# A change to a kernel

A Trainium2 kernel in Tile for eight cores. Each change is traced through the code before it is run; then its result is given, and at the end why.

## The inputs

From the reference program:

~~~python
kernel_name = 'mk_sandwich_d1_jaxref_r2_dba93c'
_drawn_inputs = setup_float32
def setup_float32(seed: int=0):
    np.random.seed(seed)
    _w = jnp.asarray
    def _L0_attn_setup():
        import math
        import jax, jax.numpy as jnp
        import numpy as np
        B, S, D, H = (2, 1024, 512, 16)
        HD = D // H
        key = jax.random.key(0)
        k1, k2, k3 = jax.random.split(key, 3)
        h = jax.random.normal(k1, (B, S, D), dtype=jnp.float32)
        Wqvk = jax.random.normal(k2, (D, 3 * D), dtype=jnp.float32) * (1.0 / math.sqrt(D))
        Wo = jax.random.normal(k3, (D, D), dtype=jnp.float32) * (1.0 / math.sqrt(D))
        return {'h': h, 'Wqvk': Wqvk, 'Wo': Wo}
    _L0_attn_in = _L0_attn_setup()
    def _L0_ffn_setup():
        import jax, jax.numpy as jnp
        import numpy as np
        B, S, D_MODEL, D_FF = (4, 1024, 512, 2048)
        def _quantum_transform(hidden, theta, w_real, w_imag):
            imag = w_imag * jnp.sin(theta + hidden * 0.1)
            quantum_phase = jnp.cos(theta) * w_real + jnp.sin(theta) * w_imag
            return hidden + quantum_phase * imag * 0.1
        key = jax.random.key(0)
        ks = jax.random.split(key, 8)
        return {'x': jax.random.normal(ks[0], (B, S, D_MODEL), dtype=jnp.float32), 'W1': jax.random.normal(ks[1], (D_MODEL, D_FF), dtype=jnp.float32) * (1.0 / np.sqrt(D_MODEL)), 'b1': jnp.zeros((D_FF,), dtype=jnp.float32), 'quantum_phases': jax.random.normal(ks[2], (D_FF,), dtype=jnp.float32) * (2.0 * np.pi), 'quantum_weights_real': jax.random.normal(ks[3], (D_FF,), dtype=jnp.float32) * 0.1, 'quantum_weights_imag': jax.random.normal(ks[4], (D_FF,), dtype=jnp.float32) * 0.1, 'W2': jax.random.normal(ks[5], (D_FF, D_MODEL), dtype=jnp.float32) * (1.0 / np.sqrt(D_FF)), 'b2': jnp.zeros((D_MODEL,), dtype=jnp.float32)}
    _L0_ffn_in = _L0_ffn_setup()
    _d = {'L0_attn_h': _L0_attn_in['h'], 'L0_attn_Wqvk': _L0_attn_in['Wqvk'], 'L0_attn_Wo': _L0_attn_in['Wo'], 'L0_ffn_W1': _L0_ffn_in['W1'], 'L0_ffn_b1': _L0_ffn_in['b1'], 'L0_ffn_quantum_phases': _L0_ffn_in['quantum_phases'], 'L0_ffn_quantum_weights_real': _L0_ffn_in['quantum_weights_real'], 'L0_ffn_quantum_weights_imag': _L0_ffn_in['quantum_weights_imag'], 'L0_ffn_W2': _L0_ffn_in['W2'], 'L0_ffn_b2': _L0_ffn_in['b2']}
    _x0 = _d['L0_attn_h']
    _d['L0_attn_h'] = jax.random.normal(jax.random.fold_in(jax.random.key(0), 1), (8, 1024, 512), dtype=_x0.dtype)
    del _x0
    return _d
def setup_float32(seed=0):
    import zlib
    import numpy as np
    out = dict(_drawn_inputs(seed))
    spreads = {'L0_ffn_b1': (0.0, 0.1), 'L0_ffn_b2': (0.0, 0.1)}
    factors = {'L0_ffn_quantum_phases': 8.0,
     'L0_ffn_quantum_weights_real': 39.4,
     'L0_ffn_quantum_weights_imag': 8.0}
    for name, (base, spread) in spreads.items():
        noise = np.random.default_rng([zlib.crc32(name.encode()), seed]).standard_normal(out[name].shape)
        drawn = base * np.exp(spread * noise) if base else spread * noise
        out[name] = jnp.asarray(drawn.astype(out[name].dtype))
    for name, factor in factors.items():
        out[name] = (out[name] * factor).astype(out[name].dtype)
    return out
def setup_inputs():
    return {k: jnp.asarray(v).astype(jnp.bfloat16) for k, v in setup_float32(0).items()}
~~~

## The kernel

This version passes the check below.

~~~python
import math
import concourse.bass as bass
import concourse.tile as tile
from concourse import mybir
from concourse.kernels.custom_comms.operand import get_peer_info
from concourse.libnrt import PhysicalAddress, logical_to_physical_core_id
BF = mybir.dt.bfloat16
F32 = mybir.dt.float32
F16 = mybir.dt.float16
ACT = mybir.ActivationFunctionType
ALU = mybir.AluOpType
S, D, H, HD, FF = 1024, 512, 16, 32, 2048
NT = S // 128
NK = D // 128
NF = FF // 128
EPS = 1e-5
SCALE = 1.0 / math.sqrt(D)
TWO_PI = 6.283185
I32, I16 = mybir.dt.int32, mybir.dt.int16
TURN = 65536.0
LIMIT = 60.0
def input_shard_spec():
    return {"L0_attn_h": (("core_a", "core_b", "hbm"), None, None)}
def kernel(tc, ins, outs):
    nc = tc.nc
    out = outs[0]
    x_d = ins["L0_attn_h"]
    with (
        tc.sbuf_pool(name="const", bufs=1) as cp,
        tc.sbuf_pool(name="act", bufs=1) as ap,
        tc.sbuf_pool(name="work", bufs=2) as wp,
        tc.sbuf_pool(name="small", bufs=6) as sp,
        tc.psum_pool(name="ps", bufs=1) as pp,
    ):
        E = mybir.EngineType
        x = ap.tile([128, NT, D], BF, name="x")
        xv = x_d[0].rearrange("(t p) d -> p t d", p=128)
        wq, wv, wk = (cp.tile([128, NK, D], BF, name=n) for n in ("wq", "wv", "wk"))
        wqv = ins["L0_attn_Wqvk"].rearrange("(k p) n -> p k n", p=128)
        wo = cp.tile([128, NK, D], BF, name="wo")
        w1 = cp.tile([128, NK, FF], BF, name="w1")
        w2 = cp.tile([128, NF, D], BF, name="w2")
        vecs = cp.tile([64, 128], BF, name="vecs")
        b2 = cp.tile([128, D], BF, name="b2")
        for t in range(4):
            (nc.sync, nc.scalar)[t % 2].dma_start(out=x[:, t, :], in_=xv[:, t, :])
        nc.sync.dma_start(out=wv[:], in_=wqv[:, :, D : 2 * D])
        nc.scalar.dma_start(out=wk[:], in_=wqv[:, :, 2 * D :])
        nc.sync.dma_start(out=wq[:], in_=wqv[:, :, 0:D])
        nc.sync.dma_start(out=x[:, 4:8, :], in_=xv[:, 4:8, :])
        for i, n in enumerate(
            ("L0_ffn_quantum_phases", "L0_ffn_quantum_weights_real", "L0_ffn_quantum_weights_imag", "L0_ffn_b1")
        ):
            nc.sync.dma_start(out=vecs[16 * i : 16 * i + 16, :], in_=ins[n].rearrange("(t p) -> t p", p=128))
        nc.sync.dma_start(out=wo[:], in_=ins["L0_attn_Wo"].rearrange("(k p) n -> p k n", p=128))
        nc.sync.dma_start(out=w1[:], in_=ins["L0_ffn_W1"].rearrange("(k p) n -> p k n", p=128))
        nc.sync.dma_start(out=w2[:], in_=ins["L0_ffn_W2"].rearrange("(k p) n -> p k n", p=128))
        nc.sync.dma_start(out=b2[:], in_=ins["L0_ffn_b2"][:].partition_broadcast(128))
        ident = cp.tile([128, 128], BF, name="ident")
        nc.vector.memset(ident[:], 1.0)
        nc.gpsimd.affine_select(
            out=ident[:], in_=ident[:], pattern=[[-1, 128]], compare_op=ALU.is_equal, fill=0.0, base=0, channel_multiplier=1
        )
        epst = cp.tile([128, 1], F32, name="epst")
        nc.vector.memset(epst[:], EPS)
        mhalf = cp.tile([128, 1], F32, name="mhalf")
        nc.vector.memset(mhalf[:], -0.5)
        v = ap.tile([128, NT, H, HD + 1], BF, name="v")
        nc.gpsimd.memset(v[:, :, :, HD : HD + 1], 1.0)
        rest = ap.tile([128, 4, D], BF, name="rest")
        nc.gpsimd.memset(rest[:], 0.0)
        o = ap.tile([128, NT, D], BF, name="o")
        warm = o[:, 0, :]
        nc.vector.memset(warm, 1.0)
        def mm_tile(dt=F32):
            t = pp.tile([128, 512], dt, name="mm", tag="mm", bufs=2)
            return t
        def low_half(i32):
            return i32.bitcast(I16).rearrange("p (n two) -> p n two", two=2)[:, :, 0]
        vt = cp.tile([128, 64], F32, name="vt")
        turns = cp.tile([128, 2, 16], F32, name="turns")
        amp = cp.tile([128, 16], F32, name="amp")
        ph, wr, wi, b1 = (vt[:, 16 * i : 16 * i + 16] for i in range(4))
        def consts():
            vt_ps = mm_tile(BF)
            nc.tensor.transpose(vt_ps[:, :64], vecs[:], ident[:64, :64])
            nc.vector.tensor_copy(vt[:], vt_ps[:, :64])
            for c in range(2):
                nc.vector.tensor_scalar(turns[:, c, :], ph, TURN / (2 * math.pi), c * TURN / 4, ALU.mult, ALU.add)
        def amplitudes():
            sc_i = cp.tile([128, 2, 16], I32, name="sc_i")
            nc.vector.tensor_copy(sc_i[:], turns[:])
            sc = cp.tile([128, 2, 16], F32, name="sc")
            sin = nc.scalar.activation(
                sc[:],
                low_half(sc_i[:].rearrange("p a b -> p (a b)")).rearrange("p (a b) -> p a b", a=2),
                ACT.Sin,
                scale=TWO_PI / TURN,
            )
            chain("sin", sin)
            tmp = cp.tile([128, 16], F32, name="tmp")
            nc.vector.tensor_mul(amp[:], sc[:, 1, :], wr)
            nc.vector.tensor_mul(tmp[:], sc[:, 0, :], wi)
            nc.vector.tensor_add(amp[:], amp[:], tmp[:])
            nc.vector.tensor_mul(amp[:], amp[:], wi)
            nc.vector.tensor_scalar(amp[:], amp[:], 0.1, None, ALU.mult)
        fill = []
        def add(cost, fn, label=None):
            fill.append((cost, fn, label))
        def capture(fn):
            at = len(fill)
            fn()
            items = fill[at:]
            del fill[at:]
            return items
        credit = [0.0]
        def run(budget):
            credit[0] += budget
            while fill and credit[0] > 0.5 * fill[0][0]:
                cost, fn, _ = fill.pop(0)
                fn()
                credit[0] -= cost
            if not fill:
                credit[0] = 0.0
        def need(label):
            while any(l == label for _, _, l in fill):
                fill.pop(0)[1]()
        def moments(src):
            st = sp.tile([128, 6], F32, name="st")
            nc.vector.bn_stats(st[:], src)
            mv = sp.tile([128, 2], F32, name="mv")
            nc.vector.bn_aggr(mv[:], st[:])
            return mv
        def stats(src):
            mv = moments(src)
            rs = sp.tile([128, 1], F32, name="rs")
            ve = sp.tile([128, 1], F32, name="ve")
            nc.gpsimd.tensor_scalar(ve[:], mv[:, 1:2], EPS, None, ALU.add)
            nc.gpsimd.tensor_tensor(rs[:], ve[:], mhalf[:], ALU.pow)
            return mv, rs
        def stats_sqrt(src):
            mv = moments(src)
            rs = sp.tile([128, 1], F32, name="rs")
            chain("sqrt", nc.scalar.activation(rs[:], mv[:, 1:2], ACT.Sqrt, bias=epst[:]))
            nc.vector.reciprocal(rs[:], rs[:])
            return mv, rs
        def normed(src, mv, rs, name, on_act=False):
            xn = wp.tile([128, D], BF, name=name, tag=name, bufs=2 if name == "yn" else 4)
            if on_act:
                nm = sp.tile([128, 1], F32, name="nm")
                nc.gpsimd.tensor_scalar(nm[:], mv[:, 0:1], rs[:], -1.0, ALU.mult, ALU.mult)
                nc.scalar.activation(xn[:], src, ACT.Identity, bias=nm[:], scale=rs[:])
            else:
                nc.vector.tensor_scalar(xn[:], src, mv[:, 0:1], rs[:], ALU.subtract, ALU.mult)
            return xn
        def transp(src, dst, on_act=False):
            ps = mm_tile(BF)
            for k in range(NK):
                nc.tensor.transpose(ps[:, k * 128 : k * 128 + 128], src[:, k * 128 : k * 128 + 128], ident[:])
            (nc.scalar.copy if on_act else nc.vector.tensor_copy)(dst, ps[:].rearrange("p (k n) -> p k n", k=NK))
        def matmuls(pairs, evac, label=None):
            def group():
                ps = mm_tile()
                for n, (lhsT, rhs) in enumerate(pairs):
                    nc.tensor.matmul(
                        ps[:], lhsT() if callable(lhsT) else lhsT, rhs, start=n == 0, stop=n == len(pairs) - 1
                    )
                evac(ps)
            add(265 * len(pairs), group, label)
        xnT = [ap.tile([128, NK, 512], BF, name=f"xnT{g}", tag=f"xnT{g}", bufs=1) for g in range(2)]
        qT = ap.tile([128, 4, S], BF, name="qT", tag="wide0", bufs=1)
        kT = ap.tile([128, 4, S], BF, name="kT", tag="wide1", bufs=1)
        def ln1(g):
            out = []
            for t in range(4):
                src = x[:, g * 4 + t, :]
                xn = normed(src, *(stats if g else stats_sqrt)(src), "xa")
                out.append(lambda xn=xn, t=t: transp(xn, xnT[g][:, :, t * 128 : t * 128 + 128], g == 0))
            return out
        top = cp.tile([128, 2, 4, 2], F32, name="top")
        def proj_qk(g, hg):
            c = hg * 128
            def evac(ps, n, dst):
                row = dst[:, hg, g * 512 : g * 512 + 512]
                (nc.scalar.copy if g == 0 and hg == 0 else nc.vector.tensor_copy)(row, ps[:])
                nc.vector.tensor_reduce(
                    out=top[:, n, hg, g : g + 1], in_=row, axis=mybir.AxisListType.X, op=ALU.max, apply_absolute_value=True
                )
            for n, (w, dst) in enumerate(((wk, kT), (wq, qT))):
                matmuls(
                    [(w[:, k, c : c + 128], xnT[g][:, k, :]) for k in range(NK)],
                    lambda ps, n=n, dst=dst: evac(ps, n, dst),
                    f"qk{g}{hg}",
                )
        def proj_v(g, t):
            matmuls(
                [(xnT[g][:, k, t * 128 : t * 128 + 128], wv[:, k, :]) for k in range(NK)],
                lambda ps: nc.scalar.copy(v[:, g * 4 + t, :, 0:HD], ps[:].rearrange("p (h e) -> p h e", h=H)),
                f"v{g}",
            )
        prev = {}
        def chain(kind, inst):
            if prev.get("kind", kind) != kind:
                prev["wall"] = prev["last"]
            if "wall" in prev:
                tc.add_manual_dep(
                    inst.ins,
                    prev["wall"].ins.name,
                    mybir.DependencyInfo(mybir.DependencyClass.NoSync, mybir.DependencyReason.DATA),
                    reason="few table switches",
                )
            prev["kind"], prev["last"] = kind, inst
        def scores(unit):
            n = len(unit)
            pt = wp.tile([128, 4, 512], BF, name="pt", tag="pt", bufs=6)
            pss = [pp.tile([128, 2, 512], F32, name="scp", tag="scp", bufs=3) for _ in range(2)]
            for c, (i, hg, tb) in enumerate(unit):
                for j in range(4):
                    nc.tensor.matmul(
                        pss[j // 2][:, j % 2, c * 128 : c * 128 + 128],
                        kT[32 * j : 32 * j + 32, hg, tb * 128 : tb * 128 + 128],
                        qT[32 * j : 32 * j + 32, hg, i * 128 : i * 128 + 128],
                        start=True,
                        stop=True,
                    )
            for half in range(2):
                ex = nc.scalar.activation(
                    pt[:, 2 * half : 2 * half + 2, : n * 128], pss[half][:, :, : n * 128], ACT.Exp, scale=SCALE
                )
                chain("exp", ex)
            for c, (i, hg, tb) in enumerate(unit):
                if i == tb:
                    dg = pt[:, :, c * 128 : c * 128 + 128]
                    nc.gpsimd.affine_select(
                        out=dg, in_=dg, pattern=[[0, 4], [1, 128]], compare_op=ALU.is_ge, fill=0.0, base=0, channel_multiplier=-1
                    )
            return pt
        def attn_out(part, where):
            po = mm_tile()
            m = len(part)
            for n, (i, hg) in enumerate(part):
                for j in range(4):
                    for tb in range(i + 1):
                        pt, c = where[i, hg, tb]
                        nc.tensor.matmul(
                            po[:, n * 132 + j * 33 : n * 132 + j * 33 + 33],
                            pt[:, j, c * 128 : c * 128 + 128],
                            v[:, tb, hg * 4 + j, :],
                            start=tb == 0,
                            stop=tb == i,
                        )
            pv = po[:, : m * 132].rearrange("p (n h e) -> p n h e", n=m, h=4)
            rc = sp.tile([128, m, 4], F32, name="rc", tag=f"rc{m}")
            nc.vector.reciprocal(rc[:], pv[:, :, :, HD])
            i, hg = part[0]
            if m == 1 or part[1][1] == hg:
                dst = o[:, i : i + m, hg * 128 : hg * 128 + 128].rearrange("p n (h e) -> p n h e", h=4)
            else:
                dst = o[:, i, hg * 128 : (hg + m) * 128].rearrange("p (n h e) -> p n h e", n=m, h=4)
            nc.vector.tensor_mul(dst, pv[:, :, :, 0:HD], rc[:].unsqueeze(3).broadcast_to([128, m, 4, HD]))
        def attention(triples, before, budget, after):
            where = {}
            late = []
            pts = []
            count = {}
            for u in range(0, len(triples) + 8, 4):
                unit = triples[u : u + 4]
                if unit:
                    for tr in unit:
                        before(*tr)
                    pts.append(scores(unit))
                    for c, tr in enumerate(unit):
                        where[tr] = (pts[-1], c)
                    late.append([(i, hg) for i, hg, tb in unit if i == tb])
                if u >= 8:
                    done = late.pop(0)
                    while done:
                        m = 1
                        if len(done) > 1 and (done[1][0] == done[0][0]) != (done[1][1] == done[0][1]):
                            m = 2
                        part, done = done[:m], done[m:]
                        need(f"v{part[-1][0] // 4}")
                        attn_out(part, where)
                        for i, _ in part:
                            count[i] = count.get(i, 0) + 1
                            if count[i] == 4:
                                after(i, pts[u // 4 - 1 :])
                run(budget(unit))
        def range_check():
            best = cp.tile([128, 2, 4], F32, name="best")
            nc.vector.tensor_tensor(best[:], top[:, :, :, 0], top[:, :, :, 1], ALU.max)
            prod = cp.tile([128, 4], F32, name="prod")
            nc.vector.tensor_mul(prod[:], best[:, 0, :], best[:, 1, :])
            nc.vector.tensor_scalar(prod[:], prod[:], 1e30, None, ALU.min)
            pm = cp.tile([128, 4, 4], BF, name="pm")
            for j in range(4):
                nc.vector.tensor_scalar(pm[:, j, :], prod[:], heads[:, j : j + 1], None, ALU.mult)
            box.append(pm)
        box = []
        def range_flag():
            pm = box[0]
            ps = mm_tile()
            nc.tensor.matmul(ps[0:1, :16], v[:, 0, 0, HD : HD + 1], pm[:].rearrange("p a b -> p (a b)"), start=True, stop=True)
            big = cp.tile([1, 1], F32, name="big")
            nc.vector.reduce_max(out=big[:], in_=ps[0:1, :16], axis=mybir.AxisListType.X)
            flag = cp.tile([1, 1], I32, name="flag")
            nc.vector.tensor_scalar(flag[:], big[:], LIMIT / SCALE, None, ALU.is_gt)
            regs.append(nc.values_load(flag[:], min_val=0, max_val=1))
        regs = []
        future = cp.tile([128, 15 * 128], BF, name="future")
        heads = cp.tile([128, 4], F32, name="heads")
        def masks():
            nc.gpsimd.memset(heads[:], 1.0)
            nc.gpsimd.affine_select(
                out=heads[:], in_=heads[:], pattern=[[-32, 4]], compare_op=ALU.is_ge, fill=0.0, base=0, channel_multiplier=1
            )
            nc.gpsimd.affine_select(
                out=heads[:], in_=heads[:], pattern=[[32, 4]], compare_op=ALU.is_ge, fill=0.0, base=31, channel_multiplier=-1
            )
        slow = cp.tile([128, 3, S], BF, name="slow")
        slow_q = cp.tile([128, 128], BF, name="slow_q")
        def exact():
            nc.gpsimd.memset(future[:], -3e38)
            nc.gpsimd.affine_select(
                out=future[:],
                in_=future[:],
                pattern=[[1, 15 * 128]],
                compare_op=ALU.is_gt,
                fill=0.0,
                base=-896,
                channel_multiplier=-1,
            )
            sc = pp.tile([128, 2, 512], F32, name="scp", tag="scp", bufs=3)
            po = mm_tile()
            flat = sc[:].rearrange("p a b -> p (a b)")
            p, pT, ks = slow[:, 0, :], slow[:, 1, :], slow[:, 2, :]
            pw = po[:].bitcast(BF)
            with tc.For_i(0, NT) as i, tc.For_i(0, 4) as hg:
                nc.vector.tensor_copy(
                    slow_q[:], qT[:, bass.ds(hg, 1), bass.ds(i * 128, 128)].rearrange("p a b -> p (a b)")
                )
                nc.vector.tensor_copy(ks, kT[:, bass.ds(hg, 1), :].rearrange("p a b -> p (a b)"))
                for j in range(4):
                    rows = slice(32 * j, 32 * j + 32)
                    for g in range(2):
                        nc.tensor.matmul(
                            sc[:, g, :], slow_q[rows, :], ks[rows, g * 512 : g * 512 + 512], start=True, stop=False
                        )
                        nc.tensor.matmul(
                            sc[:, g, :], ident[:], future[:, bass.ds(i * -128 + 896 + g * 512, 512)], start=False, stop=True
                        )
                    mx = sp.tile([128, 1], F32, name="mx", tag="mx", bufs=1)
                    nc.vector.reduce_max(out=mx[:], in_=flat, axis=mybir.AxisListType.X)
                    nc.vector.tensor_scalar(mx[:], mx[:], -SCALE, None, ALU.mult)
                    nc.scalar.activation(p, flat, ACT.Exp, bias=mx[:], scale=SCALE)
                    for tb in range(NT):
                        nc.tensor.transpose(pw[:, tb * 128 : tb * 128 + 128], p[:, tb * 128 : tb * 128 + 128], ident[:])
                    nc.vector.tensor_copy(pT, pw)
                    for tb in range(NT):
                        vv = v[:, tb, bass.ds(hg * 4 + j, 1), :].rearrange("p a b -> p (a b)")
                        nc.tensor.matmul(
                            po[:, : HD + 1], pT[:, tb * 128 : tb * 128 + 128], vv, start=tb == 0, stop=tb == NT - 1
                        )
                    rc = sp.tile([128, 1], F32, name="rcs", tag="rcs", bufs=1)
                    nc.vector.reciprocal(rc[:], po[:, HD : HD + 1])
                    nc.vector.tensor_scalar(
                        o[:, bass.ds(i, 1), bass.ds(hg * 128 + j * 32, 32)].rearrange("p a b -> p (a b)"),
                        po[:, :HD],
                        rc[:],
                        None,
                        ALU.mult,
                    )
            nc.vector.tensor_copy(rest[:], o[:, 4:8, :])
            nc.vector.memset(qT[:], 0.0)
            nc.vector.memset(v[:, :, :, 0:HD], 0.0)
        def guard(live):
            with tc.If(regs[0] != 0, preferred_fallthrough_block=False):
                exact()
                for pt in live:
                    nc.vector.memset(pt[:], 1.0)
        x1 = mine = x
        x1nT = [ap.tile([128, NK, 512], BF, name=f"x1nT{g}", tag=f"xnT{1 + g}", bufs=1) for g in range(2)]
        def post_attn(i):
            box = []
            def tr():
                box.append(wp.tile([128, NK, 128], BF, name="oT"))
                transp(o[:, i, :], box[0][:], i == 7)
            def fin(ps):
                y = wp.tile([128, D], BF, name="y")
                (nc.scalar.copy if i == 7 else nc.vector.tensor_copy)(y[:], ps[:])
                fill.insert(min(len(fill), 1), (0, lambda: norm(y), None))
            def norm(y):
                yn = normed(y[:], *stats(y[:]), "yn")
                (nc.vector if i == 7 else nc.gpsimd).tensor_add(x1[:, i, :], yn[:], x[:, i, :])
                box.append(normed(x1[:, i, :], *stats(x1[:, i, :]), "xn"))
            mms = [(lambda k=k: box[0][:, k, :], wo[:, k, :]) for k in range(NK)]
            return (
                [(280, tr, None)],
                capture(lambda: matmuls(mms, fin)),
                [(280, lambda: transp(box[1], x1nT[i // 4][:, :, (i % 4) * 128 : (i % 4) * 128 + 128], i >= 4), None)],
            )
        wide = [
            [ap.tile([128, 8, 512], BF, name=f"hb{g}_{c}", tag=f"wide{c + 2 - 2 * g}", bufs=1) for c in range(2)]
            for g in range(2)
        ]
        hb = [[wide[g][f // 8][:, f % 8, :] for f in range(NF)] for g in range(2)]
        rr = [[ap.tile([128, 512], I32, name=f"rr{f}", tag=f"rr{f % 8}", bufs=2) for f in range(NF)] for g in range(2)]
        def ffn1(g, f):
            def evac(ps):
                if f < 12 if g == 0 else f % 4 == 3:
                    nc.vector.tensor_scalar(hb[g][f], ps[:], b1[:, f : f + 1], None, ALU.add)
                else:
                    nc.scalar.activation(hb[g][f], ps[:], ACT.Identity, bias=b1[:, f : f + 1])
                nc.gpsimd.tensor_scalar(
                    rr[g][f][:], hb[g][f], 0.1 * TURN / (2 * math.pi), turns[:, 0, f : f + 1], ALU.mult, ALU.add
                )
            matmuls([(w1[:, k, f * 128 : f * 128 + 128], x1nT[g][:, k, :]) for k in range(NK)], evac, f"ffn1{g}{f // 8}")
        def ffn_act(g, f):
            s = wp.tile([128, 512], BF, name="s", tag="s", bufs=3)
            sin = nc.scalar.activation(s[:], low_half(rr[g][f][:]), ACT.Sin, scale=TWO_PI / TURN)
            chain("sin", sin)
            nc.vector.tensor_scalar(s[:], s[:], amp[:, f : f + 1], None, ALU.mult)
            nc.vector.tensor_add(hb[g][f], s[:], hb[g][f])
            nc.vector.tensor_scalar(hb[g][f], hb[g][f], 0.0, None, ALU.max)
        acc = {}
        def ffn2(i, f0, f1):
            g, t = divmod(i, 4)
            if f0 == 0:
                acc[i] = mm_tile() if i == 3 else pp.tile([128, 512], F32, name="acc", tag="scp", bufs=3)
            ps = acc[i][:]
            for f in range(f0, f1):
                nc.tensor.matmul(
                    ps, hb[g][f][:, t * 128 : t * 128 + 128], w2[:, f, :], start=f == 0, stop=f == NF - 1
                )
            if f1 == NF:
                y = wp.tile([128, D], BF, name="y")
                nc.vector.tensor_add(y[:], ps, b2[:])
                yn = normed(y[:], *(stats_sqrt if i >= 4 else stats)(y[:]), "yn")
                nc.vector.tensor_add(mine[:, i, :], yn[:], x1[:, i, :])
                gather(i)
        every = [nc.dram_tensor(f"every{i}", [8, 128, D], BF) for i in range(NT)]
        ov = out.rearrange("b (t p) d -> p b t d", p=128)
        def gather(i):
            for arm in tc.SwitchCoreId([E.Pool, E.SP], n=512):
                rank = arm.logical % 8
                base = arm.logical - rank
                def pa_of(r):
                    return PhysicalAddress.from_phys(logical_to_physical_core_id(base + r, arm.node_id_4), node_id=arm.node_id_4)
                root = pa_of(0)
                if rank == 0:
                    if i == 0:
                        cc.wait_entry_barrier(synchronizes=[])
                    nc.sync.dma_start(out=ov[:, 0, i, :], in_=mine[:, i, :])
                    inc = sum(get_peer_info(pa_of(r), root).peer_dma_mask.bit_count() for r in range(1, 8))
                    cc.wait_inc(cc.sems[i], inc, acquire=[every[i][:]])
                    nc.sync.dma_start(
                        out=out[1:8, i * 128 : i * 128 + 128, :].rearrange("b t d -> b (t d)"),
                        in_=every[i][1:8].rearrange("b t d -> b (t d)"),
                    )
                else:
                    info = get_peer_info(arm.pa, root)
                    cc.remote_dma(
                        every[i][rank],
                        mine[:, i, :],
                        remote_sem=cc.sems[i],
                        pid=root.pnc,
                        routing_id=root.rid,
                        dma_engine_mask=info.peer_dma_mask,
                    )
        with (
            tc.collective(replica_groups=[list(range(8))], shared_outs=[e[:] for e in every], sems=NT) as cc,
            tc.manual_schedule(engines={E.PE}),
        ):
            ps = mm_tile()
            for _ in range(9):
                nc.tensor.matmul(ps[:], warm[:, :128], warm, start=True, stop=True)
            turn = ln1(0)
            turn[0]()
            for t in range(4):
                if t < 3:
                    turn[t + 1]()
                proj_v(0, t)
                run(1e9)
            proj_qk(0, 0)
            run(1e9)
            junk = sp.tile([128, 1], F32, name="junk", tag="mx", bufs=1)
            chain("exp", nc.scalar.activation(junk[:], epst[:], ACT.Exp))
            turn = ln1(1)
            with tc.block(schedule_with_timeline_sim=True):
                masks()
                proj_qk(0, 1)
                for fn in turn:
                    add(280, fn)
                proj_qk(0, 2)
                proj_qk(0, 3)
                add(60, consts)
                for hg in range(4):
                    proj_qk(1, hg)
                for t in range(4):
                    if t == 2:
                        add(20, range_check, "v1")
                    proj_v(1, t)
                add(20, range_flag, "v1")
                norms = {}
                def before(i, hg, tb):
                    need(f"qk{i // 4}{hg}")
                def after(i, live):
                    if i == 3:
                        need("v1")
                        guard(live)
                        post = [post_attn(n) for n in range(4)]
                        fill.extend(post[0][0])
                        for n in range(4):
                            if n < 3:
                                fill.extend(post[n + 1][0])
                            fill.extend(post[n][1])
                            add(300, lambda: None)
                        for n in range(4):
                            add(700, lambda: None)
                            fill.extend(post[n][2])
                        for f in range(NF):
                            ffn1(0, f)
                    elif i > 3:
                        nc.vector.tensor_add(o[:, i, :], o[:, i, :], rest[:, i - 4, :])
                        tr, mm, norms[i] = post_attn(i)
                        fill[2:2] = tr
                        fill[4:4] = mm
                triples = [(i, hg, tb) for hg in range(4) for i in range(4) for tb in range(i + 1)]
                triples += [(i, hg, tb) for i in range(4, NT) for hg in range(4) for tb in range(i + 1)]
                attention(triples, before, lambda unit: 1500 if unit and unit[0][0] < 4 else 950, after)
                run(1e9)
                amplitudes()
                for f in range(NF):
                    ffn_act(0, f)
            for f in range(0, NF, 4):
                for i in range(4):
                    ffn2(i, f, f + 4)
                    if f == 8 and i < 3:
                        norms[4 + i][0][1]()
                    if f == 12 and i == 0:
                        norms[7][0][1]()
            for f in range(NF):
                ffn1(1, f)
            run(1e9)
            for f in range(NF):
                ffn_act(1, f)
            for i in range(4, 8):
                ffn2(i, 0, NF)
~~~

## The check

Each version is built for the chip and then run in the instruction-level simulator with its race detector on. The run must end, and the outputs must be finite and agree with the reference within bounds. A version can fail by a data race, a semaphore race, a deadlock, NaN or inf, wrong values, a read of memory that it has not written, or a refusal by the build. The simulator fills memory that was never written with NaN and refuses most reads of bytes that still belong to an earlier tile. Tile gives a tile its slot at its first write; tiles of one tag take their slots in the order in which the code first writes them, while other ready work may be reordered; a deadlock over slots is found when the kernel is built.

## Change 1, to the kernel above

~~~diff
--- before.py
+++ after.py
@@ -67,8 +67,6 @@
         nc.vector.memset(mhalf[:], -0.5)
         v = ap.tile([128, NT, H, HD + 1], BF, name="v")
         nc.gpsimd.memset(v[:, :, :, HD : HD + 1], 1.0)
-        rest = ap.tile([128, 4, D], BF, name="rest")
-        nc.gpsimd.memset(rest[:], 0.0)
         o = ap.tile([128, NT, D], BF, name="o")
         warm = o[:, 0, :]
         nc.vector.memset(warm, 1.0)
@@ -196,7 +194,7 @@
             matmuls(
                 [(xnT[g][:, k, t * 128 : t * 128 + 128], wv[:, k, :]) for k in range(NK)],
                 lambda ps: nc.scalar.copy(v[:, g * 4 + t, :, 0:HD], ps[:].rearrange("p (h e) -> p h e", h=H)),
-                f"v{g}",
+                f"v{g * 4 + t}",
             )
         prev = {}
         def chain(kind, inst):
@@ -279,31 +277,35 @@
                         if len(done) > 1 and (done[1][0] == done[0][0]) != (done[1][1] == done[0][1]):
                             m = 2
                         part, done = done[:m], done[m:]
-                        need(f"v{part[-1][0] // 4}")
+                        need(f"v{part[-1][0]}")
                         attn_out(part, where)
                         for i, _ in part:
                             count[i] = count.get(i, 0) + 1
                             if count[i] == 4:
-                                after(i, pts[u // 4 - 1 :])
+                                after(i)
                 run(budget(unit))
-        def range_check():
-            best = cp.tile([128, 2, 4], F32, name="best")
-            nc.vector.tensor_tensor(best[:], top[:, :, :, 0], top[:, :, :, 1], ALU.max)
-            prod = cp.tile([128, 4], F32, name="prod")
+        def range_check(g):
+            best = top[:, :, :, 0]
+            if g:
+                both = cp.tile([128, 2, 4], F32, name="both")
+                nc.vector.tensor_tensor(both[:], top[:, :, :, 0], top[:, :, :, 1], ALU.max)
+                best = both[:]
+            prod = cp.tile([128, 4], F32, name=f"prod{g}")
             nc.vector.tensor_mul(prod[:], best[:, 0, :], best[:, 1, :])
             nc.vector.tensor_scalar(prod[:], prod[:], 1e30, None, ALU.min)
-            pm = cp.tile([128, 4, 4], BF, name="pm")
+            pm = cp.tile([128, 4, 4], BF, name=f"pm{g}")
             for j in range(4):
                 nc.vector.tensor_scalar(pm[:, j, :], prod[:], heads[:, j : j + 1], None, ALU.mult)
-            box.append(pm)
-        box = []
-        def range_flag():
-            pm = box[0]
+            pms.append(pm)
+        pms = []
+        def range_flag(g):
             ps = mm_tile()
-            nc.tensor.matmul(ps[0:1, :16], v[:, 0, 0, HD : HD + 1], pm[:].rearrange("p a b -> p (a b)"), start=True, stop=True)
-            big = cp.tile([1, 1], F32, name="big")
+            nc.tensor.matmul(
+                ps[0:1, :16], v[:, 0, 0, HD : HD + 1], pms[g][:].rearrange("p a b -> p (a b)"), start=True, stop=True
+            )
+            big = cp.tile([1, 1], F32, name=f"big{g}")
             nc.vector.reduce_max(out=big[:], in_=ps[0:1, :16], axis=mybir.AxisListType.X)
-            flag = cp.tile([1, 1], I32, name="flag")
+            flag = cp.tile([1, 1], I32, name=f"flag{g}")
             nc.vector.tensor_scalar(flag[:], big[:], LIMIT / SCALE, None, ALU.is_gt)
             regs.append(nc.values_load(flag[:], min_val=0, max_val=1))
         regs = []
@@ -319,7 +321,9 @@
             )
         slow = cp.tile([128, 3, S], BF, name="slow")
         slow_q = cp.tile([128, 128], BF, name="slow_q")
-        def exact():
+        def exact(g):
+            n = (g + 1) * 512
+            nt = n // 128
             nc.gpsimd.memset(future[:], -3e38)
             nc.gpsimd.affine_select(
                 out=future[:],
@@ -332,34 +336,34 @@
             )
             sc = pp.tile([128, 2, 512], F32, name="scp", tag="scp", bufs=3)
             po = mm_tile()
-            flat = sc[:].rearrange("p a b -> p (a b)")
-            p, pT, ks = slow[:, 0, :], slow[:, 1, :], slow[:, 2, :]
-            pw = po[:].bitcast(BF)
-            with tc.For_i(0, NT) as i, tc.For_i(0, 4) as hg:
+            flat = sc[:].rearrange("p a b -> p (a b)")[:, :n]
+            p, pT, ks = slow[:, 0, :n], slow[:, 1, :n], slow[:, 2, :n]
+            pw = po[:].bitcast(BF)[:, :n]
+            with tc.For_i(4 * g, 4 * g + 4) as i, tc.For_i(0, 4) as hg:
                 nc.vector.tensor_copy(
                     slow_q[:], qT[:, bass.ds(hg, 1), bass.ds(i * 128, 128)].rearrange("p a b -> p (a b)")
                 )
-                nc.vector.tensor_copy(ks, kT[:, bass.ds(hg, 1), :].rearrange("p a b -> p (a b)"))
+                nc.vector.tensor_copy(ks, kT[:, bass.ds(hg, 1), :n].rearrange("p a b -> p (a b)"))
                 for j in range(4):
                     rows = slice(32 * j, 32 * j + 32)
-                    for g in range(2):
+                    for c in range(g + 1):
                         nc.tensor.matmul(
-                            sc[:, g, :], slow_q[rows, :], ks[rows, g * 512 : g * 512 + 512], start=True, stop=False
+                            sc[:, c, :], slow_q[rows, :], ks[rows, c * 512 : c * 512 + 512], start=True, stop=False
                         )
                         nc.tensor.matmul(
-                            sc[:, g, :], ident[:], future[:, bass.ds(i * -128 + 896 + g * 512, 512)], start=False, stop=True
+                            sc[:, c, :], ident[:], future[:, bass.ds(i * -128 + 896 + c * 512, 512)], start=False, stop=True
                         )
                     mx = sp.tile([128, 1], F32, name="mx", tag="mx", bufs=1)
                     nc.vector.reduce_max(out=mx[:], in_=flat, axis=mybir.AxisListType.X)
                     nc.vector.tensor_scalar(mx[:], mx[:], -SCALE, None, ALU.mult)
                     nc.scalar.activation(p, flat, ACT.Exp, bias=mx[:], scale=SCALE)
-                    for tb in range(NT):
+                    for tb in range(nt):
                         nc.tensor.transpose(pw[:, tb * 128 : tb * 128 + 128], p[:, tb * 128 : tb * 128 + 128], ident[:])
                     nc.vector.tensor_copy(pT, pw)
-                    for tb in range(NT):
+                    for tb in range(nt):
                         vv = v[:, tb, bass.ds(hg * 4 + j, 1), :].rearrange("p a b -> p (a b)")
                         nc.tensor.matmul(
-                            po[:, : HD + 1], pT[:, tb * 128 : tb * 128 + 128], vv, start=tb == 0, stop=tb == NT - 1
+                            po[:, : HD + 1], pT[:, tb * 128 : tb * 128 + 128], vv, start=tb == 0, stop=tb == nt - 1
                         )
                     rc = sp.tile([128, 1], F32, name="rcs", tag="rcs", bufs=1)
                     nc.vector.reciprocal(rc[:], po[:, HD : HD + 1])
@@ -370,16 +374,11 @@
                         None,
                         ALU.mult,
                     )
-            nc.vector.tensor_copy(rest[:], o[:, 4:8, :])
-            nc.vector.memset(qT[:], 0.0)
-            nc.vector.memset(v[:, :, :, 0:HD], 0.0)
-        def guard(live):
-            with tc.If(regs[0] != 0, preferred_fallthrough_block=False):
-                exact()
-                for pt in live:
-                    nc.vector.memset(pt[:], 1.0)
+        def guard(g):
+            with tc.If(regs[g] != 0, preferred_fallthrough_block=False):
+                exact(g)
         x1 = mine = x
-        x1nT = [ap.tile([128, NK, 512], BF, name=f"x1nT{g}", tag=f"xnT{1 + g}", bufs=1) for g in range(2)]
+        x1nT = [ap.tile([128, NK, 512], BF, name=f"x1nT{g}", tag=f"xnT{2 - g}", bufs=1) for g in range(2)]
         def post_attn(i):
             box = []
             def tr():
@@ -493,44 +492,70 @@
                     add(280, fn)
                 proj_qk(0, 2)
                 proj_qk(0, 3)
+                add(0, lambda: range_check(0), "flag0")
                 add(60, consts)
-                for hg in range(4):
-                    proj_qk(1, hg)
+                proj_qk(1, 0)
+                add(20, lambda: range_flag(0), "flag0")
                 for t in range(4):
-                    if t == 2:
-                        add(20, range_check, "v1")
                     proj_v(1, t)
-                add(20, range_flag, "v1")
+                proj_qk(1, 1)
+                late_qk = []
+                for hg in (2, 3):
+                    late_qk += capture(lambda: proj_qk(1, hg))
+                late_qk.append((0, lambda: range_check(1), "flag1"))
+                ready = [0, 0]
                 norms = {}
                 def before(i, hg, tb):
                     need(f"qk{i // 4}{hg}")
-                def after(i, live):
-                    if i == 3:
-                        need("v1")
-                        guard(live)
+                def after(i):
+                    g = i // 4
+                    ready[g] += 1
+                    if ready[g] < 4:
+                        return
+                    if g == 0:
+                        need("flag0")
+                        guard(0)
                         post = [post_attn(n) for n in range(4)]
                         fill.extend(post[0][0])
                         for n in range(4):
                             if n < 3:
                                 fill.extend(post[n + 1][0])
                             fill.extend(post[n][1])
-                            add(300, lambda: None)
+                            if n % 2:
+                                fill.append(late_qk.pop(0))
                         for n in range(4):
-                            add(700, lambda: None)
+                            if n % 2:
+                                fill.append(late_qk.pop(0))
                             fill.extend(post[n][2])
+                        fill.extend(late_qk)
                         for f in range(NF):
                             ffn1(0, f)
-                    elif i > 3:
-                        nc.vector.tensor_add(o[:, i, :], o[:, i, :], rest[:, i - 4, :])
-                        tr, mm, norms[i] = post_attn(i)
-                        fill[2:2] = tr
-                        fill[4:4] = mm
-                triples = [(i, hg, tb) for hg in range(4) for i in range(4) for tb in range(i + 1)]
-                triples += [(i, hg, tb) for i in range(4, NT) for hg in range(4) for tb in range(i + 1)]
-                attention(triples, before, lambda unit: 1500 if unit and unit[0][0] < 4 else 950, after)
+                            if f == 1:
+                                add(20, lambda: range_flag(1), "flag1")
+                    else:
+                        need("flag1")
+                        guard(1)
+                triples = [(i, hg, tb) for g in range(2) for hg in range(4) for i in range(4 * g, 4 * g + 4) for tb in range(i + 1)]
+                attention(triples, before, lambda unit: 950, after)
+                amplitudes()
+                for f in range(8):
+                    ffn_act(0, f)
+                rest = fill[:]
+                del fill[:]
+                post = [post_attn(n) for n in range(4, 8)]
+                fill.extend(post[0][0])
+                for n in range(4):
+                    norms[4 + n] = post[n][2]
+                    fill.extend(rest[:1])
+                    del rest[:1]
+                    if n < 3:
+                        fill.extend(post[n + 1][0])
+                    fill.extend(post[n][1])
+                    fill.extend(rest[:1])
+                    del rest[:1]
+                fill.extend(rest)
                 run(1e9)
-                amplitudes()
-                for f in range(NF):
+                for f in range(8, NF):
                     ffn_act(0, f)
             for f in range(0, NF, 4):
                 for i in range(4):
~~~

### Trace

**Step 1, hunks in order.**
- `rest` (SBUF tile and memset) is removed.
- `proj_v` labels become `v{g*4+t}`; `need` and `after(i)` follow suit.
- `range_check(g)` and `range_flag(g)` use tiles `both`, `prod{g}`, `pm{g}`, `big{g}`, `flag{g}`, plus `pms` and `regs`.
- `exact(g)` covers only rows `4g..4g+3` and keys below `n = (g+1)*512`; its `rest`, `qT` and `v` clean-ups go. `guard(g)` loses `live`.
- `x1nT{g}` moves to tag `xnT{2-g}`.
- The fill order, `late_qk`, `after`, the triples (hg-major in both halves), a flat budget of 950, and the tail order change.

**Step 2, removed `rest`.** The old readers were `nc.vector.tensor_add(o..., rest...)` and the copy in `exact`; both are gone. The new `rest = fill[:]` is a Python list bound before use. The outer `box` becomes `pms`, and `post_attn` keeps its own `box`. No dangling name remains.

**Step 3, v labels.** Group 0's v runs under `run(1e9)`, so `need("v0")` to `need("v3")` find nothing. `v4..v7` are queued in order and popped from the front, so `need("v6")` also leaves v4 and v5 done. In a two-entry part the entries share hg, with i rising, so `part[-1][0]` is the larger. In group 1 diagonals lie at least 5 triples apart, so two never meet within one i sequence in a unit; across `(7,hg),(4,hg+1)` the distance is 5 as well. Covered.

**Step 4, flags.** `range_check(0)` is queued behind `proj_qk(0,3)`, so all of `top[..., 0]` is written. It reads `best[:, 0, :]`, a strided [128,4] fp32 SBUF operand, legal on VectorE. `range_check(1)` closes `late_qk`; `proj_qk(1,0)` and `(1,1)` come earlier, so `top[..., 1]` is complete. `heads` is written by `masks()` first. `range_check(0)` runs before `range_check(1)` and `range_flag(0)` before `range_flag(1)`, so `pms` and `regs` index correctly. `need("flag0")` and `need("flag1")` precede the guards. The `flag1` flag item is queued at k=11, well ahead of the last unit.

**Step 5, `late_qk` count.** `capture` yields 2+2 items plus `range_check`, five. Two pops at odd n in the first loop, two in the second, then `extend` with the check. Order is qk12a, qk12b, qk13a, qk13b, check. Could `need("qk12")` be a no-op because the items are not queued yet? Triples: 40 in group 0 (units 0..9), 104 in group 1 (units 10..35). Unit 9 holds `(3,3,0..3)`, retired at k=11, where all four `ready[0]` counts are met and the items are queued. hg=2 of group 1 starts at triple 40+52=92, unit 23; hg=3 at 118, unit 29. Both follow k=11. qk11 is needed at unit 16 and is in the first list.

**Step 6, does `ffn_act(0, 0..7)` read `rr` before `ffn1` writes it?** The old `run(1e9)` ahead of it is gone, and no `need("ffn100")` stands there, so the credits decide.
- k=0: 950, pop 1060, -110. k=1: -220. k=2: three 280 items, -110. k=3: 280 and 1060, -500. k=4: 450, none.
- k=5: `need` takes qk02b free; 1400, pop, 340. k=6: qk03b, check, consts, 170. k=7: 60. k=8: -50. k=9: flag 20 and v4, -180. k=10: v5, -290. k=11: v6, -400. k=12: 550 exceeds 530, v7, -510. k=13: 440. k=14: qk11a, 330. k=15: qk11b then tr0, -60.
- By the end of k=22, 6590 is available and 6140 is spent through mm3, leaving 450. k=23: `need` takes qk12b free.
- k=23..37 give 450+15*950=14700. Before `ffn1` stand four 280 items and two 1060 items, 3240. That leaves 11460, less 20 for the flag: 10.79 groups, and the half rule makes 11.

So f=0..10 have run; f=0..7 are written before `ffn_act` reads them. `rest` keeps five `ffn1` items, f=11..15. Margin is three.

**Step 7, the post-attention order.** For group 0, mm0's `fin` inserts norm0 behind the next item, tr2. mm1 puts norm1 behind a qk item. mm2 is followed by mm3, so norm2 sits behind mm3, and mm3's `fin` gives [norm2, norm3, qk, ...]; two `y` tiles fit `bufs=2`. All precede `post[0][2]`, so `box[1]` exists. At most two `oT` live. Four `xn` tiles are consumed by the transposes, which all precede ffn1(0,1) and hence guard(1). For rows 4..7, mm7 leads the remaining items; norm7 runs within `run(1e9)`. `norms[4+n]` is set for all four before `ffn2` calls them.

**Step 8, tags.** `x1nT0` on `xnT2` is now unshared: needed, since `late_qk` still reads `xnT[1]` after `x1nT0` is first written. `x1nT1` shares `xnT1`; its first write is `norms[4+i][0][1]()` at f==8, after every qk and v projection. `hb[1]` takes wide0 and wide1 after guard(1), the last read of `qT` and `kT`. `rr` has two slots per residue, enough for all 16 of g=0; g=1 follows `ffn_act(0,·)`.

**Step 9, `pt` and PSUM.** An i=7 row spans at most three units and retires two later: five `pt` tiles out of 6. scp takes 6 banks and mm 2. During `ffn2`, accumulators hold three scp slots and one mm slot, leaving one mm for the transposes.

**Step 10, `exact(g)`.** g=0: c=0, start 896-128i, 512..896, end at most 1408. g=1: i 4..7, starts 0..384 and 512..896, within 1920. `pw` is 1024 bf16 wide, cut to n. For g=0 only bank 0 of `sc` is read, and it is written. The dynamic `qT` slice at guard(0) names columns i*128 with i<4, written under qk0*; `v` tb<4 is written. Is dropping the `live` memset harmful? Any bad `o` row of half g is wholly overwritten by `exact(g)`, and guard(1) follows the last `attn_out` of (7,3). The branch is unlikely anyway: normalised rows give about 32*4*4/22.6, near 23, against `LIMIT` 60.

**Step 11, activation order.** The Sin calls of f=0..7 chain behind the last Exp; the later `ffn1` evacuations use Identity unchained, and norms use `pow`. No cycle arises: nothing before the last Exp depends on a Sin. The Trainium skill says cheap functions appear in every set, so Identity needs no switch.

**Step 12, weighing.** No fault was found. The riskiest new access is `ffn_act(0, f)` reading `rr[0][f]` without draining the list; the budget `lambda unit: 950` over 38 trips closes it, with 11 groups issued for 8 needed. What remains open is builder handling of a second `tc.If` with loops, which the printed lines use in the same form as the first. The forecast is a pass.

Verdict before the run: it passes the check (chance of passing: 85 in 100).

### Result

The version passed the check.

## Why change 1 passed

A near version deadlocked:

~~~text
concourse.bass_interp.DeadlockException: Deadlock detected!
Tile x1nT0_157 (needed by I-1707, InstTensorCopy from kernel.py::158) is waiting for a slot of tag 'xnT1' of pool 'act' (bufs=1); all of that tag's slots are held by xnT1_149.
Tile mm_1779 (needed by I-1780, InstMatmult from kernel.py::157) is waiting for a slot of tag 'mm' (without tag= or offset=, a tile's tag is its name) of pool 'ps' (bufs=2); all of that tag's slots are held by mm_1702, mm_1773.
If the tiles on a line above must be live at the same time, raise bufs= for their tag or give some of them another tag.
[cut]
~~~

From that version to this one:

~~~diff
--- before.py
+++ after.py
@@ -379,5 +379,5 @@
                 exact(g)
         x1 = mine = x
-        x1nT = [ap.tile([128, NK, 512], BF, name=f"x1nT{g}", tag=f"xnT{1 + g}", bufs=1) for g in range(2)]
+        x1nT = [ap.tile([128, NK, 512], BF, name=f"x1nT{g}", tag=f"xnT{2 - g}", bufs=1) for g in range(2)]
         def post_attn(i):
             box = []
~~~

The easiest place to break is `x1nT`, because `late_qk` now leaves readers of `xnT[1]` behind the first write of `x1nT0`. The second loop in `after` queues x0, qk13a, x1, x2, qk13b, x3, where xN stands for `post[N][2]`. x0, x1 and x2 fill `x1nT[0]`, while qk13a and qk13b still read `xnT[1]`.

With `tag=f"xnT{1 + g}"`, `x1nT0` needs the only slot of `xnT1`. The message says that I-1707, a tensor copy, waits for it while `xnT1_149` holds it. The numbering fits x0 as mm_1702 with its copy I-1707, likely x1 as mm_1773, and x2 as mm_1779 with first transpose I-1780. x0 and x1 hold both `mm` slots, since their copies cannot write. PE runs in written order (`manual_schedule`), so qk13b stays behind x2, and `xnT1` is never released. Nothing reaches a chip.

`tag=f"xnT{2 - g}"` gives `x1nT0` the unshared `xnT2`. `x1nT1` takes `xnT1`, and its first write, `norms[4 + i][0][1]()` at `f == 8`, follows every projection. The earlier passing kernel used `1 + g` safely: all group 1 projections were queued before `post`, and `need("v1")` ran those still left in the queue. The rule, a slot at first write with one buffer, comes from the stated Tile behaviour and the message.

The trace in hindsight. The forecast was right. Step 8 decided it: it named `x1nT0` on `xnT2` as needed because `late_qk` reads `xnT[1]` later, though it did not follow the alternative to its deadlock. Step 12 ranked the `rr` read as riskiest instead; the near run shows the tag was a sharper edge.

Step 2 is false in counting the copy in `exact` among the readers of `rest`: `nc.vector.tensor_copy(rest[:], o[:, 4:8, :])` wrote it. That line is gone too, so no name dangles.

Step 6 recounts correctly: 38 trips, 11 groups, five items left.

Step 7 is false in "mm7 leads the remaining items": of those five, two are queued at n == 0, two at n == 1 and one at n == 2, so mm7 is the last item queued. Norm7 still runs within `run(1e9)`, behind norm6.

Step 11 is false in "the later `ffn1` evacuations use Identity unchained": of f=11..15, f=11 meets `f < 12` and goes to `nc.vector.tensor_scalar`; only four use Identity.

Step 10's "near 23" rests on guessed maxima of 4; whether the guarded branch ran is not shown. The pass settles step 12's doubt that the builder takes a second `tc.If` with loops.

To carry over. When projections are moved later in a manually ordered PE queue, check each single-buffer tag they read: the next tile of that tag must have its first write after the last moved reader, or its blocked evacuations can hold the PSUM slots that PE needs to reach that reader.
